# A change to a kernel

A Trainium2 kernel in raw Bass. Each change is traced through the code before it is run; then its result is given, and at the end why.

## The inputs

From the reference program:

~~~python
kernel_name = 'mk_flamingo_gated_d2_seqx_r8_35eef1'
~~~

The reference program's inputs, by name, type and shape:

~~~text
x: float32 [128, 64, 128]
ctx_1024: float32 [128, 64, 128]
g_xattn: float32 [2]
g_ffn: float32 [2]
L0_xattn_Wq: float32 [128, 128]
L0_xattn_bq: float32 [128]
L0_xattn_Wk: float32 [128, 128]
L0_xattn_bk: float32 [128]
L0_xattn_Wv: float32 [128, 128]
L0_xattn_bv: float32 [128]
L0_xattn_Wo: float32 [128, 128]
L0_xattn_bo: float32 [128]
L0_ffn_Wr: float32 [128, 8]
L0_ffn_br: float32 [8]
L0_ffn_W1: float32 [8, 128, 512]
L0_ffn_b1: float32 [8, 512]
L0_ffn_W2: float32 [8, 512, 128]
L0_ffn_b2: float32 [8, 128]
L0_ffn_gamma: float32 [128]
L0_ffn_beta: float32 [128]
L0_ffn_token_mask: int32 [4, 256]
L1_ffn_sim_matrix: float32 [128, 16]
L1_ffn_gates: float32 [16]
L1_ffn_q_proj: float32 [16, 128, 128]
L1_ffn_k_proj: float32 [16, 128, 128]
L1_ffn_v_proj: float32 [16, 128, 128]
L1_ffn_o_proj: float32 [16, 128, 128]
~~~

## The kernel

This version passes the check below. Parts that the changes do not touch are left out, as marked.

~~~python
from contextlib import ExitStack
import concourse.bass as bass
from concourse import mybir
ALU = mybir.AluOpType
ACT = mybir.ActivationFunctionType
F32 = mybir.dt.float32
BF16 = mybir.dt.bfloat16
I32 = mybir.dt.int32
U32 = mybir.dt.uint32
AX = mybir.AxisListType
P = 128
B, SEQ, DM = 128, 64, 128
N = B * SEQ
T = N // P
NH = 16
HD = DM // NH
SCALE = float(HD) ** -0.5
G = 4
E0, F0 = 8, 512
# ... lines 20 to 24 left out
EPS = 1e-5
BAND = 4
# ... lines 27 to 32 stand in the diff
C = 2
def build(nc, x, ctx_in, g_xattn, g_ffn, Wq, bq, Wk, bk, Wv, bv, Wo, bo, Wr, br, W1, b1, W2, b2,
          gamma, beta, token_mask, sim_matrix, gates, q_proj, k_proj, v_proj, o_proj, out):
    with ExitStack() as stack:
        def sb(name, shape, dt=F32):
            return stack.enter_context(nc.sbuf_tensor(name, shape, dt))
        def sem(name):
            return stack.enter_context(nc.semaphore(name))
        x_d = x.rearrange("b s d -> (b s) d").rearrange("(t p) d -> p t d", p=P)
        out_d = out.rearrange("b s d -> (b s) d").rearrange("(t p) d -> p t d", p=P)
# ... lines 43 to 50 left out
        before = sb("before", [P, P], BF16)
# ... lines 52 to 76 left out
        bv_sb = sb("bv_sb", [P, 2, DM])
        bo_sb = sb("bo_sb", [P, DM])
        br_sb = sb("br_sb", [P, E0])
# ... lines 80 to 82 left out
        tg = sb("tg", [P, 4])
        tgbo = sb("tgbo", [P, DM])
        xres = sb("xres", [P, T, DM])
        hres = sb("hres", [P, T, DM])
        stats = sb("stats", [P, 3, 6])
        mv = sb("mv", [P, 3, 2])
        veps = sb("veps", [P, 3])
        root = sb("root", [P, 3])
        squares = sb("squares", [P, 1])
        norm = sb("norm", [P, 1])
        xn = sb("xn", [P, DM])
# ... lines 94 to 98 left out
        vx = sb("vx", [P, 2, 2, G, 2, 2, W1COL])
        es = sb("es", [P, 2, G, 2, 2 * SEQ])
        mx = sb("mx", [P, NH])
        pT = sb("pT", [P, 2, G, P])
# ... lines 103 to 105 left out
        ytmp = sb("ytmp", [P, DM])
        hn = sb("hn", [P, DM])
        hT = sb("hT", [P, P])
        lg = sb("lg", [P, E0])
        mx8 = sb("mx8", [P, 8])
        ix8 = sb("ix8", [P, 8], U32)
        topv = sb("topv", [P, T, 2])
        topi = sb("topi", [P, T, 2])
# ... lines 114 to 170 left out
        rw = sb("rw", [P, T, E1])
# ... lines 172 to 188 left out
        result = sb("result", [P, 2, DM])
        psS = stack.enter_context(nc.psum_tensor("psS", [P, G, 512], F32))
        psT = stack.enter_context(nc.psum_tensor("psT", [P, 512], F32))
        psP = stack.enter_context(nc.psum_tensor("psP", [P, 512], F32))
        psR = stack.enter_context(nc.psum_tensor("psR", [P, 512], F32))
        psO = stack.enter_context(nc.psum_tensor("psO", [P, 512], F32))
        o_ps = psO[:, 0:NH * W1COL].rearrange("p (h w) -> p h w", w=W1COL)
        y_ps = psO[:, 272:400]
# ... lines 197 to 206 left out
        variances = sem("variances")
        roots = sem("roots")
        x_norm = sem("x_norm")
        xc_ps = sem("xc_ps")
        xc_sb = sem("xc_sb")
        proj = sem("proj")
        qx_w = sem("qx_w")
        kT_w = sem("kT_w")
        vx_w = sem("vx_w")
        scores = sem("scores")
        shifted = sem("shifted")
        probs = sem("probs")
        pT_ps = sem("pT_ps")
        pT_sb = sem("pT_sb")
        av = sem("av")
        o_norm = sem("o_norm")
        oT_p = sem("oT_p")
        oT_s = sem("oT_s")
        y_p = sem("y_p")
        y_s = sem("y_s")
        h_norm = sem("h_norm")
        h_kept = sem("h_kept")
        hT_p = sem("hT_p")
        hT_s = sem("hT_s")
        lg_p = sem("lg_p")
        lg_s = sem("lg_s")
        top = sem("top")
        top_kept = sem("top_kept")
# ... lines 235 to 263 left out
        rw_s = sem("rw_s")
        ewts = sem("ewts")
        xs_s = sem("xs_s")
        xsT_p = sem("xsT_p")
        xsT_s = sem("xsT_s")
        qkv_p = sem("qkv_p")
        qkv_s = sem("qkv_s")
# ... lines 271 to 279 left out
        ao_s = sem("ao_s")
        z_p = sem("z_p")
        z_s = sem("z_s")
        res_s = sem("res_s")
        res_out = [sem(f"res_out{j}") for j in range(2)]
# ... lines 285 to 290 left out
        def number(k, off):
            return off if k is None else k * 2 + off
        def tile(a, k, off):
            if k is None:
                return a[:, off]
            half = a[:, :, :].rearrange("p (k j) d -> p k j d", j=2)
            return half[:, bass.ds(k + off // 2, 1), off % 2, :].rearrange("p o d -> p (o d)")
# ... lines 298 to 303 stand in the diff
            hi -= (hi - lo + 1) % 2
            for s in range(first, lo):
                step(None, s)
            with engine.Fori(0, (hi - lo + 1) // 2) as k:
                for j in range(2):
                    step(k, lo + j)
            for s in range(hi + 1, last + 1):
                step(None, s)
# ... lines 312 to 323 left out
        def _(sp):
            for s in LOOPED:
                sp.sem_inc(s, C)
            for dst, src in LOADS:
                sp.dma_start(dst, src).then_inc(loads, 16)
# ... lines 329 to 358 left out
            with sp.Fori(0, E0 // 2) as k:
                for j in range(2):
                    sp.wait_ge(yrow_ps, k * (2 * XT) + C)
                    one = bass.ds(k, 1)
                    sp.dma_start(w1_sb[:, j, :], w1_d[one, j].rearrange("o c f -> (o c) f")).then_inc(w_in[j], 16)
                    sp.dma_start(w2_sb[:, j, :, :], w2_d[one, j].rearrange("o p f c -> (o p) f c")).then_inc(w_in[j], 16)
                    with nc.allow_non_contiguous_dma(reason="one bias per partition"):
                        sp.dma_start(b1_sb[:, j, :], b1_d[one, j].rearrange("o p f -> (o p) f")).then_inc(w_in[j], 16)
                    sp.dma_start(b2_sb[:, j, :], b2_d[one, j].rearrange("o q c -> (o q) c").broadcast_to([P, DM])).then_inc(w_in[j], 16)
                    for m in range(XT):
                        t = j * XT + m
                        if t >= 2:
                            sp.wait_ge(rT_ps, k * (2 * XT) + t - 1 + C)
                        else:
                            sp.wait_ge(rT_ps, k * (2 * XT) + C)
                        sp.dma_start(rows_in[:, t % 2, :, :], in_d[one, j, m].rearrange("o p r d -> (o p) r d")).then_inc(rows_in_s[t % 2], 16)
# ... lines 375 to 378 left out
            for s in rows_out_s:
                sp.wait_ge(s, 16 * XT * (E0 // 2) + C)
            def load_ctx2(k, off):
                i = number(k, off)
                after(sp, xc_ps, T + i - 1)
                sp.dma_start(ctok[:, off % 2, :], tile(ctx_d, k, off)).then_inc(ctx_s[off % 2], 16)
                after(sp, vx_w, 2 * T + i * 2 - 2)
                half = ctxdup_d.rearrange("s (k j) b d -> s k j b d", j=2)[:, :, off % 2]
# ... lines 387 to 399 stand in the diff
        def _(pool):
            steps = []
# ... lines 402 to 415 left out
            for h in range(2):
                rows = slice(h * SEQ, (h + 1) * SEQ)
# ... lines 418 to 424 left out
                           allow_small_or_imprecise_dtypes=True))
            make(pool.iota(caps[:, :], pattern=[[CAP, E0]], base=0, channel_multiplier=0,
# ... lines 427 to 444 stand in the diff
            with pool.Fori(0, T // RING) as k:
# ... lines 446 to 465 left out
            def step(k, off):
                n = number(k, off)
                after(pool, variances, T + 5 + n + 5)
                pool.tensor_tensor(root[:, :], veps[:, :], powr[:, 0:3], ALU.pow).then_inc(roots, 1)
                if k is not None or 0 <= off + 4 < T:
                    xt = tile(xres, k, off + 4)
                    after(pool, moe_n, n + 5)
                    pool.sem_inc(taken, 1)
                    pool.tensor_tensor(moen[:, :], moen[:, :], tggamma[:, :], ALU.mult)
                    pool.tensor_tensor(xt, xt, tgbeta[:, :], ALU.add).then_inc(x2_s, 1)
                    after(pool, x2_s, 2 * n + 9)
                    pool.sem_inc(taken, 1)
                    pool.tensor_tensor(xt, xt, moen[:, :], ALU.add).then_inc(x2_s, 1)
                if k is not None or 0 <= off < T:
                    after(pool, squares_s, n + 1)
                    after(pool, lg_s, T + n)
                    pool.tensor_tensor(norm[:, :], squares[:, :], powr[:, 0:1], ALU.pow).then_inc(norm_s, 1)
                    after(pool, h_norm, T + n + 1)
                    pool.sem_inc(taken, 1)
                    pool.tensor_copy(tile(hres, k, off), hn[:, :]).then_inc(h_kept, 1)
                if k is not None or 0 <= off + 6 < T:
                    fetch(k, off + 6)
# ... lines 488 to 492 left out
        def _(dve):
            dve.wait_ge(made, MADE)
            dve.wait_ge(loads, 16 * len(LOADS))
            dve.tensor_reduce(headmask4[:, :], ident[:, :].rearrange("p (g h d) -> p h g d", g=G, h=4),
                              AX.XY, ALU.add).then_inc(prep, 1)
            dve.wait_ge(prep, 1)
            for b in range(2):
                dve.tensor_copy(headmask[:, b, :, :], headmask4[:, :].unsqueeze(2).broadcast_to([P, 4, SEQ])).then_inc(prep, 1)
            dve.tensor_copy(ident_bf[:, :], ident[:, :]).then_inc(prep, 1)
            dve.tensor_copy(ones_bf[:, :], ones[:, :]).then_inc(prep, 1)
            dve.memset(vx[:, :, :, :, :, :, :], 0.0).then_inc(prep, 1)
            dve.wait_ge(prep, 6)
            for h in range(2):
                dve.memset(vx[h * SEQ:(h + 1) * SEQ, :, :, :, :, h, HD].rearrange("p u b g h -> p (u b g h)"), 1.0).then_inc(prep, 1)
            dve.wait_ge(tanhs, 1)
            dve.tensor_scalar(tgbo[:, :], bo_sb[:, :], tg[:, 0:1], None, ALU.mult).then_inc(prep, 1)
            dve.wait_ge(prep, 9)
            dve.tensor_copy(mx[:, 0:1], tg[:, 0:1]).then_inc(consts, 1)
            dve.memset(mv[:, :, :], 1.0)
# ... lines 512 to 522 stand in the diff
            def norm_heads():
                dve.reciprocal(rc[:, :], o_ps[:, :, HD])
                dve.drain()
                dve.tensor_tensor(osb[:, :, :], o_ps[:, :, 0:HD], rc[:, :].unsqueeze(2).broadcast_to([P, NH, HD]),
                                  ALU.mult).then_inc(o_norm, 1)
            def step(k, off):
                n = number(k, off)
# ... lines 530 to 536 stand in the diff
                    for b in range(2):
                        q = psP[:, b * SEQ:(b + 1) * SEQ].unsqueeze(1).broadcast_to([P, 4, SEQ])
# ... lines 539 to 598 stand in the diff
            dve.wait_ge(simprep, 3)
            dve.tensor_tensor(simn[:, :], sim_sb[:, :], simsq[:, :], ALU.mult)
            dve.wait_ge(tanhs, 2)
            dve.tensor_scalar(sig[:, :], sig[:, :], 1.0, None, ALU.add)
# ... lines 603 to 607 left out
            dve.wait_ge(top_kept, 2 * T + C)
            dve.tensor_tensor(dist[:, :], topv[:, :, 0], topv[:, :, 1], ALU.subtract).then_inc(routes_d, 1)
# ... lines 610 to 628 left out
            def count(op, against):
# ... lines 630 to 720 left out
            def add_bias(k, t):
# ... lines 722 to 724 left out
                dve.tensor_tensor(rows_out[:, t % 2, :, :], yb[t % 2][:, 0:2 * P].rearrange("p (r d) -> p r d", r=2),
                                  b2_sb[:, t // XT, :].unsqueeze(1).broadcast_to([P, 2, DM]), ALU.add).then_inc(yrow_sb, 1)
            with dve.Fori(0, E0 // 2) as k:
                for t in range(2 * XT):
# ... lines 729 to 736 left out
                        dve.wait_ge(w_in[t // XT], k * 64 + 64 + C)
# ... lines 738 to 744 stand in the diff
                if has(4):
                    gt = tile(gate, k, off + 4)
# ... lines 747 to 755 stand in the diff
                    after(dve, xc_ps, T + n + 3)
                    after(dve, scores, T + n + 2)
                    if has(3):
                        after(dve, x2_s, 2 * n + 8)
                    for b in range(2):
                        q = psP[:, b * SEQ:(b + 1) * SEQ].unsqueeze(1).broadcast_to([P, 4, SEQ])
                        dve.tensor_tensor(qx[:, b, :, :], q, headmask[:, b, :, :], ALU.mult).then_inc(qx_w, 1)
# ... lines 763 to 777 left out
                if has(-1):
                    dve.scalar_tensor_tensor(lgr[:, :], lg_ps, norm[:, 0:1], sig[:, :], ALU.mult, ALU.subtract).then_inc(lg_s, 1)
# ... lines 780 to 814 left out
                if has(4):
                    after(dve, x2_s, 2 * n + 8)
                    dve.tensor_scalar(moen[:, :], moe2[:, :], mv[:, 0, 0:1], root[:, 0:1], ALU.subtract, ALU.mult).then_inc(moe_n, 1)
                if has(0):
                    after(dve, hT_p, T + n)
                    after(dve, h_kept, T + n)
                    dve.tensor_scalar(hn[:, :], x3, mv[:, 2, 0:1], root[:, 2:3], ALU.subtract, ALU.mult).then_inc(h_norm, 1)
                if has(3):
                    after(dve, xc_ps, T + n + 3)
                    dve.tensor_scalar(xn[:, :], tile(xres, k, off + 3), mv[:, 1, 0:1], root[:, 1:2],
                                      ALU.subtract, ALU.mult).then_inc(x_norm, 1)
# ... lines 826 to 828 left out
                if has(0):
                    dve.tensor_tensor_reduce(hsq[:, :], hn[:, :], hn[:, :], 1.0, 1e-12, ALU.mult, ALU.add, squares[:, 0:1]).then_inc(squares_s, 1)
# ... lines 831 to 840 stand in the diff
                i = number(k, off)
                rwi = tile(rw, k, off)
                for c in range(4):
                    after(dve, z_p, i * 4 + c + 1)
                    dve.tensor_tensor(z[:, 4 * c:4 * c + 4, :], zb[c % 3][:, :].rearrange("p (e d) -> p e d", e=4),
                                      rwi[:, 4 * c:4 * c + 4].unsqueeze(2).broadcast_to([P, 4, DM]), ALU.mult).then_inc(z_s, 1)
                dve.drain()
                dve.tensor_reduce(zsum[:, :], z[:, :, :].rearrange("p e d -> p d e"), AX.X, ALU.add)
                dve.drain()
# ... lines 850 to 856 stand in the diff
                if has(-1):
                    after(dve, sc_p, n)
                    after(dve, pr_e, n - 1)
                    dve.scalar_tensor_tensor(sc[:, :], psT[:, 2 * P:3 * P], float(DM) ** -0.5, causal[:, :], ALU.mult, ALU.add)
                    dve.drain()
                    dve.tensor_reduce(scmax[:, :], sc[:, :], AX.X, ALU.max, negate=True).then_inc(sc_m, 1)
                if has(1):
                    weigh(k, off + 1)
                if has(-1):
                    after(dve, pr_e, n)
                    dve.reciprocal(screc[:, :], scsum[:, :])
                    dve.drain()
                    after(dve, prT_p, n - 1)
                    dve.tensor_scalar(prn[:, :], pr[:, :], screc[:, 0:1], None, ALU.mult).then_inc(pr_s, 1)
                if has(0):
                    after(dve, qkv_p, n + 1)
                    after(dve, ao_p, n - 1)
                    after(dve, qkT_p, n)
# ... lines 875 to 900 stand in the diff
                    after(act, oT_p, n)
                if has(-2):
                    after(act, hT_p, n - 1)
                if has(2):
                    after(act, proj, n + 2)
# ... lines 906 to 922 stand in the diff
                for t in range(2 * XT):
# ... lines 924 to 932 left out
                    for f in range(FB):
# ... lines 934 to 943 stand in the diff
                    after(act, hT_p, T + n)
                if has(2):
# ... lines 946 to 957 stand in the diff
                if has(2):
                    act.wait_ge(vdup_s[off % 2], (n + 2 - off % 2) * 16 + 32 + C)
                    after(act, av, T + n + 1)
                    for h in range(2):
                        rows = slice(h * SEQ, (h + 1) * SEQ)
# ... lines 963 to 974 stand in the diff
                if has(-1):
                    after(act, qkT_p, n)
                    act.copy(qkT[:, :], psT[:, 0:2 * P]).then_inc(qkT_s, 1)
                    after(act, sc_m, n)
                    after(act, pr_s, n - 1)
                    act.activation(pr[:, :], sc[:, :], ACT.Exp, bias=scmax[:, 0:1], accum_out=scsum[:, :]).then_inc(pr_e, 1)
                if has(1):
                    for c in range(2):
                        evacuate_shares(n + 1, (off + 1) % 2, c)
                if has(-1):
                    after(act, prT_p, n)
                    after(act, ao_p, n - 1)
                    act.copy(prT[:, :], psT[:, 3 * P:4 * P]).then_inc(prT_s, 1)
                if has(1):
                    evacuate_shares(n + 1, (off + 1) % 2, 2)
                if has(-1):
                    after(act, ao_p, n)
                    after(act, z_p, 4 * n - 4)
# ... lines 993 to 999 stand in the diff
            def score_products(start):
                for b in range(2):
                    for hj in range(2):
                        for g in range(G):
                            rows = slice(32 * g, 32 * g + 32)
                            m = pe.matmul(psS[:, g, (2 * b + hj) * SEQ:(2 * b + hj + 1) * SEQ],
# ... lines 1006 to 1014 stand in the diff
            def value_products(buffer):
                for b in range(2):
                    for g in range(G):
# ... lines 1018 to 1022 left out
                m.then_inc(av, 1)
            def step(k, off):
                n = number(k, off)
                def has(lag):
                    return k is not None or 0 <= off + lag < T
                if has(1):
                    after(pe, qx_w, 2 * n + 4)
# ... lines 1030 to 1035 stand in the diff
                if has(2):
                    after(pe, x_norm, n + 3)
                    pe.transpose(psT[:, 0:P], xn[:, :], ident[:, :])
                    pe.wait_ge(ctx_s[off % 2], (n + 2 - off % 2) * 8 + 16 + C)
                    pe.transpose(psT[:, P:2 * P], ctok[:, off % 2, :], ident[:, :]).then_inc(xc_ps, 1)
                if has(-1):
                    after(pe, o_norm, n)
                    pe.transpose(psT[:, 2 * P:3 * P], osb[:, :, :].rearrange("p h d -> p (h d)"), ident[:, :]).then_inc(oT_p, 1)
                if has(-2):
# ... lines 1045 to 1051 stand in the diff
                    after(pe, kT_w, n + 2)
                    after(pe, vx_w, 2 * n + 4)
                    pe.matmul(psP[:, 0:P], wq_sb[:, :], xT[:, :], start=True, stop=True)
                    pe.matmul(psP[:, P:2 * P], wk_sb[:, :], cT[:, :, 0, :], start=True, stop=True)
# ... lines 1056 to 1063 stand in the diff
                if has(-1):
                    after(pe, oT_s, n)
                    pe.matmul(y_ps, oT[:, :], wo_sb[:, :], start=True, stop=True).then_inc(y_p, 1)
                if has(-2):
                    after(pe, hT_s, n - 1)
                    pe.matmul(psO[:, 400:400 + E0], hT[:, :], wr_sb[:, :], start=True, stop=True).then_inc(lg_p, 1)
                if has(0):
# ... lines 1071 to 1077 stand in the diff
                pe.wait_ge(searched, n + 1 + C)
                pe.matmul(psP[:, 0:E0], ones_bf[:, :], counts[:, :], start=True, stop=True).then_inc(counted, 1)
            pe.wait_ge(searched, 33 + C)
            pe.matmul(psP[:, 0:E0], ones_bf[:, :], counts[:, :], start=True, stop=True).then_inc(counted, 1)
            for r in range(2):
# ... lines 1083 to 1085 left out
                pe.matmul(psR[:, :], ones_bf[:, :], f, start=True, stop=True).then_inc(counted, 1)
# ... lines 1087 to 1100 left out
            with pe.Fori(0, E0 // 2) as k:
                for t in range(2 * XT):
# ... lines 1103 to 1120 left out
                                      w1_sb[:, t // XT, f * P:(f + 1) * P], rowsT[:, t % 2, :], start=True, stop=True)
                    m.then_inc(hid_ps, 1)
# ... lines 1123 to 1132 stand in the diff
                    after(pe, shifted, T + n + 1)
# ... lines 1134 to 1139 stand in the diff
                    pe.wait_ge(ctx_s[off % 2], 8 * T + (n + 2 - off % 2) * 8 + 16 + C)
                    pe.transpose(psT[:, 0:P], ctok[:, off % 2, :], ident[:, :])
                    after(pe, x_norm, T + n + 3)
                    after(pe, qx_w, 2 * T + 2 * n + 4)
                    pe.transpose(psP[:, 0:P], xn[:, :], ident[:, :]).then_inc(xc_ps, 1)
                if has(-1):
# ... lines 1146 to 1153 stand in the diff
                    after(pe, hT_s, T + n)
                    pe.matmul(lg_ps, hT[:, :], simn[:, :], start=True, stop=True).then_inc(lg_p, 1)
                if has(0):
# ... lines 1157 to 1163 stand in the diff
                for e in range(4 * c, 4 * c + 4):
                    m = pe.transpose(psS[:, c % 2, (e % 4) * P:(e % 4 + 1) * P], xs[:, e, :], ident[:, :])
                m.then_inc(xsT_p, 1)
            def project(n, buffer, c):
                if c == 0:
                    after(pe, qkv_s, n - 1)
                after(pe, xsT_s, n * 4 + c + 1)
                for e in range(4 * c, 4 * c + 4):
                    m = pe.matmul(pq[buffer][:, 0:3 * DM], xsT[:, buffer, e, :], wqkv[:, e, :], start=(e == 0), stop=(e == E1 - 1))
                if c == 3:
                    m.then_inc(qkv_p, 1)
            def out_products(n, c):
                after(pe, ao_s, n + 1)
# ... lines 1177 to 1188 stand in the diff
                    after(pe, prT_s, n - 1)
                    pe.transpose(psT[:, 0:P], qkv[:, o, 0:P], ident[:, :])
                    pe.transpose(psT[:, P:2 * P], qkv[:, o, P:2 * P], ident[:, :]).then_inc(qkT_p, 1)
                if has(0):
                    project(n, b, 0)
                if has(-1):
                    after(pe, qkT_s, n)
# ... lines 1196 to 1201 stand in the diff
                if has(-1):
# ... lines 1203 to 1223 stand in the diff
        'L1_ffn_q_proj', 'L1_ffn_k_proj', 'L1_ffn_v_proj', 'L1_ffn_o_proj']
_OUTS = [((128, 64, 128), 'float32')]
# ... lines 1226 to 1243 left out
~~~

## The check

Each version is built for the chip and then run in the instruction-level simulator with its race detector on. The run must end, and the outputs must be finite and agree with the reference within bounds. A version can fail by a data race, a semaphore race, a deadlock, NaN or inf, wrong values, a read of memory that it has not written, or a refusal by the build. The simulator fills memory that was never written with NaN and refuses most reads of bytes that still belong to an earlier tile.

## Change 1, to the kernel above

~~~diff
--- before.py
+++ after.py
@@ -27,6 +27,7 @@
 NEG = -1.0e30
 LOWEST = -3.0e38
 SATURATED = 16.635532
+E_LAG = 2
 RING = 8
 SKIP = 1 << 20
 W1COL = HD + 1
@@ -298,6 +299,8 @@
         def after(engine, semaphore, count):
             if not isinstance(count, int) or count > 0:
                 engine.wait_ge(semaphore, count + C)
+        def upto(count, total):
+            return min(count, total) if isinstance(count, int) else count
         def run_steps(engine, first, last, before, behind, step):
             lo = -before
             hi = T - 1 - behind
@@ -387,13 +390,13 @@
                 src = half[:, off // 2] if k is None else half[:, bass.ds(k + off // 2, 1)].rearrange("s o b d -> s (o b) d")
                 for h in range(2):
                     sp.dma_start(vdup[h * SEQ:(h + 1) * SEQ, off % 2, :, :], src).then_inc(vdup_s[off % 2], 16)
-            with sp.Fori(0, T // 2) as k:
-                for j in range(2):
-                    load_ctx2(k, j)
-            with sp.Fori(0, T // 2) as k:
-                for j in range(2):
-                    after(sp, res_s, number(k, j) + 1)
-                    sp.dma_start(tile(out_d, k, j), result[:, j, :]).then_inc(res_out[j], 16)
+            def step(k, off):
+                if k is not None or 0 <= off + 3 < T:
+                    load_ctx2(k, off + 3)
+                if k is not None or 0 <= off - 4 < T:
+                    after(sp, res_s, number(k, off) - 3)
+                    sp.dma_start(tile(out_d, k, off - 4), result[:, off % 2, :]).then_inc(res_out[off % 2], 16)
+            run_steps(sp, -3, T + 3, -4, 3, step)
             for s in res_out:
                 sp.wait_ge(s, 16 * (T // 2) + C)
         @block.gpsimd
@@ -427,18 +430,18 @@
                            allow_small_or_imprecise_dtypes=True))
             def step(k, off):
                 n = number(k, off)
-                after(pool, variances, n + 4)
+                after(pool, variances, n + 3)
                 pool.tensor_tensor(root[:, 0:2], veps[:, 0:2], powr[:, 0:2], ALU.pow).then_inc(roots, 1)
-                if k is not None or 0 <= off - 1 < T:
-                    after(pool, h_norm, n)
+                if k is not None or 0 <= off - 3 < T:
+                    after(pool, top, 2 * n - 4)
                     pool.sem_inc(taken, 1)
-                    pool.tensor_copy(tile(hres, k, off - 1), hn[:, :]).then_inc(h_kept, 1)
+                    pool.tensor_copy(tile(topv, k, off - 3), mx8[:, 0:2]).then_inc(top_kept, 1)
+                    pool.tensor_copy(tile(topi, k, off - 3), ix8[:, 0:2]).then_inc(top_kept, 1)
                 if k is not None or 0 <= off - 2 < T:
-                    after(pool, top, 2 * n - 2)
+                    after(pool, h_norm, n - 1)
                     pool.sem_inc(taken, 1)
-                    pool.tensor_copy(tile(topv, k, off - 2), mx8[:, 0:2]).then_inc(top_kept, 1)
-                    pool.tensor_copy(tile(topi, k, off - 2), ix8[:, 0:2]).then_inc(top_kept, 1)
-            run_steps(pool, -3, T + 1, -2, 3, step)
+                    pool.tensor_copy(tile(hres, k, off - 2), hn[:, :]).then_inc(h_kept, 1)
+            run_steps(pool, -2, T + 2, -3, 2, step)
             pool.wait_ge(simprep, 2)
             pool.tensor_tensor(simsq[:, :], simsq[:, :], powr[:, 0:E1], ALU.pow).then_inc(simprep, 1)
             pool.wait_ge(zeroed, 16 * (ROWS // P // 16))
@@ -512,11 +515,11 @@
             dve.memset(veps[:, :], 1.0)
             dve.drain()
             s4 = psS[:, :, 0:2 * P].rearrange("p g (a k) -> p g a k", k=SEQ)
-            def shift_scores(done, i, buffer):
-                after(dve, scores, done + i + 1)
+            def maxima(i):
+                after(dve, scores, i + 1)
                 dve.tensor_reduce(mx[:, :].rearrange("p (g a) -> p g a", g=G), s4, AX.X, ALU.max)
-                dve.drain()
-                after(dve, pT_ps, 2 * (done + i) - 2)
+            def shift_scores(i, buffer):
+                after(dve, pT_ps, 2 * i - 2)
                 dve.tensor_tensor(es[:, buffer].rearrange("p g b (a k) -> p g (b a) k", k=SEQ), s4,
                                   mx[:, :].rearrange("p (g a) -> p g a", g=G).unsqueeze(3).broadcast_to([P, G, 4, SEQ]),
                                   ALU.subtract).then_inc(shifted, 1)
@@ -530,7 +533,62 @@
                 def has(lag):
                     return k is not None or 0 <= off + lag < T
                 if has(1):
-                    shift_scores(0, n + 1, (off + 1) % 2)
+                    after(dve, proj, n + 2)
+                    for h in range(2):
+                        rows = slice(h * SEQ, (h + 1) * SEQ)
+                        v = psP[rows, 2 * P:4 * P].rearrange("p (b g j h d) -> p (b g) j h d", b=2, g=G, j=2, h=2)[:, :, h, :, :]
+                        bvv = bv_sb[rows, :, :].rearrange("p b (g j h d) -> p (b g) j h d", g=G, j=2, h=2)[:, :, h, :, :]
+                        after(dve, av, n)
+                        dst = vx[rows, (off + 1) % 2, :, :, :, h, 0:HD].rearrange("p b g h d -> p (b g) h d")
+                        dve.tensor_tensor(dst, v, bvv, ALU.add).then_inc(vx_w, 1)
+                if has(-1):
+                    after(dve, av, n)
+                if has(-2):
+                    after(dve, y_p, n - 1)
+                if has(-3):
+                    after(dve, lg_p, n - 2)
+                if has(-1):
+                    after(dve, oT_p, n - 1)
+                    norm_heads()
+                if has(-2):
+                    dve.scalar_tensor_tensor(ytmp[:, :], y_ps, tg[:, 0:1], tgbo[:, :], ALU.mult, ALU.add).then_inc(y_s, 1)
+                if has(-3):
+                    after(dve, top_kept, 2 * n - 6)
+                    dve.tensor_tensor(lg[:, :], psO[:, 400:400 + E0], br_sb[:, :], ALU.add).then_inc(lg_s, 1)
+                dve.drain()
+                if has(-2):
+                    x1 = tile(xres, k, off - 2)
+                    dve.tensor_tensor(x1, x1, ytmp[:, :], ALU.add)
+                if has(2):
+                    dve.bn_stats(stats[:, 0, :], tile(xres, k, off + 2))
+                if has(-3):
+                    dve.max(mx8[:, :], lg[:, :]).then_inc(top, 1)
+                dve.drain()
+                if has(-2):
+                    dve.bn_stats(stats[:, 1, :], x1)
+                if has(2):
+                    dve.bn_aggr(mv[:, 0, :], stats[:, 0, :])
+                if has(-3):
+                    dve.max_index(ix8[:, :], mx8[:, :], lg[:, :]).then_inc(top, 1)
+                dve.drain()
+                if has(-2):
+                    dve.bn_aggr(mv[:, 1, :], stats[:, 1, :])
+                    dve.drain()
+                dve.tensor_scalar(veps[:, 0:2], mv[:, 0:2, 1], EPS, None, ALU.add).then_inc(variances, 1)
+                if has(1):
+                    maxima(n + 1)
+                after(dve, roots, n + 3)
+                if has(2):
+                    after(dve, xc_ps, n + 2)
+                    dve.tensor_scalar(xn[:, :], tile(xres, k, off + 2), mv[:, 0, 0:1], root[:, 0:1],
+                                      ALU.subtract, ALU.mult).then_inc(x_norm, 1)
+                if has(-2):
+                    after(dve, hT_p, n - 2)
+                    after(dve, h_kept, n - 2)
+                    dve.tensor_scalar(hn[:, :], x1, mv[:, 1, 0:1], root[:, 1:2], ALU.subtract, ALU.mult).then_inc(h_norm, 1)
+                dve.drain()
+                if has(1):
+                    shift_scores(n + 1, (off + 1) % 2)
                 if has(2):
                     after(dve, proj, n + 3)
                     after(dve, scores, n + 2)
@@ -539,60 +597,10 @@
                         dve.scalar_tensor_tensor(qx[:, b, :, :], q, bq_sb[:, 0:1], headmask[:, b, :, :],
                                                  ALU.add, ALU.mult).then_inc(qx_w, 1)
                     dve.tensor_scalar(kT[:, :], psP[:, P:2 * P], bk_sb[:, 0:1], None, ALU.add).then_inc(kT_w, 1)
-                if has(0):
-                    after(dve, av, n + 1)
-                if has(-1):
-                    after(dve, y_p, n)
-                if has(-2):
-                    after(dve, lg_p, n - 1)
-                if has(0):
-                    after(dve, oT_p, n)
-                    norm_heads()
-                if has(-1):
-                    dve.scalar_tensor_tensor(ytmp[:, :], y_ps, tg[:, 0:1], tgbo[:, :], ALU.mult, ALU.add).then_inc(y_s, 1)
-                if has(-2):
-                    after(dve, top_kept, 2 * n - 4)
-                    dve.tensor_tensor(lg[:, :], psO[:, 400:400 + E0], br_sb[:, :], ALU.add).then_inc(lg_s, 1)
-                if has(2):
-                    for h in range(2):
-                        rows = slice(h * SEQ, (h + 1) * SEQ)
-                        v = psP[rows, 2 * P:4 * P].rearrange("p (b g j h d) -> p (b g) j h d", b=2, g=G, j=2, h=2)[:, :, h, :, :]
-                        bvv = bv_sb[rows, :, :].rearrange("p b (g j h d) -> p (b g) j h d", g=G, j=2, h=2)[:, :, h, :, :]
-                        dst = vx[rows, off % 2, :, :, :, h, 0:HD].rearrange("p b g h d -> p (b g) h d")
-                        dve.tensor_tensor(dst, v, bvv, ALU.add).then_inc(vx_w, 1)
-                dve.drain()
-                if has(-1):
-                    x1 = tile(xres, k, off - 1)
-                    dve.tensor_tensor(x1, x1, ytmp[:, :], ALU.add)
-                if has(3):
-                    dve.bn_stats(stats[:, 0, :], tile(xres, k, off + 3))
-                if has(-2):
-                    dve.max(mx8[:, :], lg[:, :]).then_inc(top, 1)
-                dve.drain()
-                if has(-1):
-                    dve.bn_stats(stats[:, 1, :], x1)
-                if has(3):
-                    dve.bn_aggr(mv[:, 0, :], stats[:, 0, :])
-                if has(-2):
-                    dve.max_index(ix8[:, :], mx8[:, :], lg[:, :]).then_inc(top, 1)
-                dve.drain()
-                if has(-1):
-                    dve.bn_aggr(mv[:, 1, :], stats[:, 1, :])
-                    dve.drain()
-                dve.tensor_scalar(veps[:, 0:2], mv[:, 0:2, 1], EPS, None, ALU.add).then_inc(variances, 1)
-                after(dve, roots, n + 4)
-                if has(3):
-                    after(dve, xc_ps, n + 3)
-                    dve.tensor_scalar(xn[:, :], tile(xres, k, off + 3), mv[:, 0, 0:1], root[:, 0:1],
-                                      ALU.subtract, ALU.mult).then_inc(x_norm, 1)
-                if has(-1):
-                    after(dve, hT_p, n - 1)
-                    after(dve, h_kept, n - 1)
-                    dve.tensor_scalar(hn[:, :], x1, mv[:, 1, 0:1], root[:, 1:2], ALU.subtract, ALU.mult).then_inc(h_norm, 1)
-                if k is None and off == 0:
+                if k is None and off == 1:
                     dve.wait_ge(x_in, 32)
             dve.wait_ge(x_in, 16)
-            run_steps(dve, -3, T + 1, -2, 3, step)
+            run_steps(dve, -2, T + 2, -3, 2, step)
             dve.tensor_tensor(simsq[:, :], sim_sb[:, :], sim_sb[:, :], ALU.mult).then_inc(simprep, 1)
             dve.wait_ge(counted, 1 + C)
             dve.tensor_scalar(simsq[:, :], psT[:, 0:E1], 1e-12, None, ALU.add).then_inc(simprep, 1)
@@ -738,7 +746,7 @@
                     if t >= 1:
                         add_bias(k, t - 1)
                 add_bias(k, 2 * XT - 1)
-            def step(k, off):
+            def attend_band(k, off):
                 n = number(k, off)
                 def has(lag):
                     return k is not None or 0 <= off + lag < T
@@ -747,9 +755,10 @@
                     dve.wait_ge(fetched_s[off % 2], (n + 4 - off % 2) * 16 + 32)
                     dve.scalar_tensor_tensor(moe[:, :], fetched[:, off % 2, 0, :], gt[:, 0:1], tile(hres, k, off + 4), ALU.mult, ALU.add)
                 if has(1):
-                    shift_scores(T, n + 1, (off + 1) % 2)
-                else:
-                    dve.drain()
+                    maxima(T + n + 1)
+                dve.drain()
+                if has(1):
+                    shift_scores(T + n + 1, (off + 1) % 2)
                 if has(4):
                     dve.scalar_tensor_tensor(moe2[:, :], fetched[:, off % 2, 1, :], gt[:, 1:2], moe[:, :], ALU.mult, ALU.add).then_inc(merged, 1)
                 if has(2):
@@ -831,10 +840,10 @@
                 dve.drain()
                 if has(-1):
                     dve.tensor_scalar(tile(rw, k, off - 1), gpr[:, :], grec[:, 0:1], None, ALU.mult).then_inc(rw_s, 1)
-            run_steps(dve, -4, T + 1, -2, 6, step)
             def weigh(k, off):
                 i = number(k, off)
                 after(dve, xsT_p, i * 4)
+                after(dve, h_kept, T + i + 1)
                 dve.tensor_tensor(xs[:, :, :], tile(hres, k, off).unsqueeze(1).broadcast_to([P, E1, DM]),
                                   tile(rw, k, off).unsqueeze(2).broadcast_to([P, E1, DM]), ALU.mult).then_inc(xs_s, 1)
             def combine(k, off):
@@ -850,7 +859,7 @@
                 dve.wait_ge(res_out[off % 2], (i - off % 2) * 8 + C)
                 dve.scalar_tensor_tensor(result[:, off % 2, :], zsum[:, :], tg[:, 3:4], tile(xres, k, off),
                                          ALU.mult, ALU.add).then_inc(res_s, 1)
-            def step(k, off):
+            def attend_experts(k, off):
                 n = number(k, off)
                 def has(lag):
                     return k is not None or 0 <= off + lag < T
@@ -875,26 +884,32 @@
                     dve.tensor_copy(qkv[:, off % 2, :], pq[off % 2][:, 0:3 * DM]).then_inc(qkv_s, 1)
                 if has(-1):
                     combine(k, off - 1)
-            run_steps(dve, -1, T + 1, -2, 1, step)
+            def step(k, off):
+                if k is not None or off <= T + 1:
+                    attend_band(k, off)
+                if k is not None or off >= 1:
+                    attend_experts(k, off - E_LAG)
+            run_steps(dve, -4, T + 3, -3, 6, step)
         @block.scalar
         def _(act):
             act.wait_ge(loads, 16 * len(LOADS))
             act.activation(tg[:, :], g_sb[:, :], ACT.Tanh).then_inc(tanhs, 1)
             act.activation(sig[:, :], sig[:, :], ACT.Exp, scale=-1.0).then_inc(tanhs, 1)
             act.wait_ge(consts, 1)
-            def evacuate_probs(done, i):
-                for b in range(2):
-                    after(act, pT_ps, 2 * (done + i) + b + 1)
-                    after(act, av, done + i)
-                    act.copy(pT[:, b].rearrange("p g k -> p (g k)"), psR[:, :]).then_inc(pT_sb, 1)
-            def exponentials(done, i, buffer):
-                after(act, shifted, done + i + 1)
+            def evacuate_probs(i, b):
+                after(act, pT_ps, 2 * i + b + 1)
+                after(act, av, i)
+                act.copy(pT[:, b].rearrange("p g k -> p (g k)"), psR[:, :]).then_inc(pT_sb, 1)
+            def exponentials(i, buffer):
+                after(act, shifted, i + 1)
                 e = es[:, buffer].rearrange("p g b k -> p (g b k)")
                 act.activation(e, e, ACT.Exp, scale=SCALE).then_inc(probs, 1)
             def step(k, off):
                 n = number(k, off)
                 def has(lag):
                     return k is not None or 0 <= off + lag < T
+                if has(0):
+                    evacuate_probs(n, 0)
                 if has(2):
                     after(act, xc_ps, n + 3)
                 if has(-1):
@@ -906,17 +921,17 @@
                     act.copy(xT[:, :], psT[:, 0:P]).then_inc(xc_sb, 1)
                     act.copy(cT[:, :, :, :], psT[:, P:2 * P].rearrange("p (b k) -> p b k", b=2).unsqueeze(2)
                              .broadcast_to([P, 2, 2, SEQ])).then_inc(xc_sb, 1)
-                if has(0):
-                    evacuate_probs(0, n)
                 if has(-1):
                     after(act, y_p, n - 1)
                     act.copy(oT[:, :], psT[:, 2 * P:3 * P]).then_inc(oT_s, 1)
                 if has(-2):
                     after(act, lg_p, n - 2)
                     act.copy(hT[:, :], psT[:, 3 * P:4 * P]).then_inc(hT_s, 1)
-                if has(1):
-                    exponentials(0, n + 1, (off + 1) % 2)
-            run_steps(act, -3, T + 1, -2, 3, step)
+                if has(0):
+                    evacuate_probs(n, 1)
+                if has(1):
+                    exponentials(n + 1, (off + 1) % 2)
+            run_steps(act, -2, T + 1, -2, 3, step)
             act.wait_ge(routes_d, 1)
             act.activation(gexp[:, 1, :], dist[:, :], ACT.Exp, scale=-1.0).then_inc(gexp_s, 1)
             with act.Fori(0, E0 // 2) as k:
@@ -934,10 +949,12 @@
                         m = act.activation(hidT[:, t % 2, f, :], psS[:, 2 * (t % 2) + f // 2, (f % 2) * 256:(f % 2) * 256 + 256],
                                            ACT.Gelu, bias=b1_sb[:, j, f:f + 1])
                     m.then_inc(hid_sb, 1)
-            def step(k, off):
+            def attend_band(k, off):
                 n = number(k, off)
                 def has(lag):
                     return k is not None or 0 <= off + lag < T
+                if has(0):
+                    evacuate_probs(T + n, 0)
                 if has(2):
                     after(act, xc_ps, T + n + 3)
                 if has(-1):
@@ -946,12 +963,12 @@
                     after(act, scores, T + n + 2)
                     act.copy(kT[:, :], psT[:, 0:P]).then_inc(kT_w, 1)
                 if has(0):
-                    evacuate_probs(T, n)
+                    evacuate_probs(T + n, 1)
                 if has(-1):
                     after(act, lg_p, T + n - 1)
                     act.copy(hT[:, :], psT[:, 3 * P:4 * P]).then_inc(hT_s, 1)
                 if has(1):
-                    exponentials(T, n + 1, (off + 1) % 2)
+                    exponentials(T + n + 1, (off + 1) % 2)
                 if has(-1):
                     after(act, g_in, n)
                     act.activation(gex[:, :], relu[:, :], ACT.Exp, bias=nomax[:, 0:1]).then_inc(g_ex, 1)
@@ -963,12 +980,11 @@
                         v = vdup[rows, off % 2, :, :].rearrange("p b (g j h d) -> p (b g) j h d", g=G, j=2, h=2)[:, :, h, :, :]
                         dst = vx[rows, off % 2, :, :, :, h, 0:HD].rearrange("p b g h d -> p (b g) h d")
                         act.copy(dst, v).then_inc(vx_w, 1)
-            run_steps(act, -4, T + 1, -2, 6, step)
             def evacuate_shares(n, buffer, c):
                 after(act, xsT_p, n * 4 + c + 1)
                 after(act, qkv_p, n - 1)
                 act.copy(xsT[:, buffer, 4 * c:4 * c + 4, :].rearrange("p e t -> p (e t)"), psS[:, c % 2, :]).then_inc(xsT_s, 1)
-            def step(k, off):
+            def attend_experts(k, off):
                 n = number(k, off)
                 def has(lag):
                     return k is not None or 0 <= off + lag < T
@@ -993,7 +1009,12 @@
                     act.copy(aoT[:, :], psT[:, 0:P]).then_inc(ao_s, 1)
                 if has(1):
                     evacuate_shares(n + 1, (off + 1) % 2, 3)
-            run_steps(act, -1, T + 1, -2, 1, step)
+            def step(k, off):
+                if k is not None or off <= T + 1:
+                    attend_band(k, off)
+                if k is not None or off >= 1:
+                    attend_experts(k, off - E_LAG)
+            run_steps(act, -4, T + 3, -3, 6, step)
         @block.tensor
         def _(pe):
             pe.wait_ge(consts, 1)
@@ -1006,9 +1027,9 @@
                                           qx[rows, b, 2 * hj:2 * hj + 2, :], kT[rows, b * SEQ:(b + 1) * SEQ],
                                           start=start, stop=True, skip_group_check=not start)
                 m.then_inc(scores, 1)
-            def turn_probs(done, i, buffer, b):
-                after(pe, probs, done + i + 1)
-                after(pe, pT_sb, 2 * (done + i) + b)
+            def turn_probs(i, buffer, b):
+                after(pe, probs, i + 1)
+                after(pe, pT_sb, 2 * i + b)
                 for g in range(G):
                     m = pe.transpose(psR[:, g * P:(g + 1) * P], es[:, buffer, g, b, :], ident[:, :])
                 m.then_inc(pT_ps, 1)
@@ -1030,6 +1051,8 @@
                     after(pe, kT_w, n + 2)
                     after(pe, shifted, n + 1)
                     score_products(True)
+                if has(0):
+                    turn_probs(n, off % 2, 0)
                 after(pe, xc_sb, min(2 * T, 2 * n + 4) if k is None else 2 * n + 4)
                 after(pe, oT_s, n - 1)
                 after(pe, hT_s, n - 2)
@@ -1045,7 +1068,7 @@
                     after(pe, h_norm, n - 1)
                     pe.transpose(psT[:, 3 * P:4 * P], hn[:, :], ident[:, :]).then_inc(hT_p, 1)
                 if has(0):
-                    turn_probs(0, n, off % 2, 0)
+                    turn_probs(n, off % 2, 1)
                 if has(2):
                     after(pe, xc_sb, 2 * n + 6)
                     after(pe, qx_w, 2 * n + 4)
@@ -1056,8 +1079,6 @@
                     for b in range(2):
                         m = pe.matmul(psP[:, (2 + b) * P:(3 + b) * P], cT[:, b, :, :], wv_sb[:, :], start=True, stop=True)
                     m.then_inc(proj, 1)
-                if has(0):
-                    turn_probs(0, n, off % 2, 1)
                 after(pe, o_norm, min(T, n) if k is None else n)
                 after(pe, y_s, n - 1)
                 after(pe, lg_s, n - 2)
@@ -1071,7 +1092,7 @@
                     after(pe, pT_sb, 2 * n + 2)
                     after(pe, vx_w, 2 * n + 2)
                     value_products(off % 2)
-            run_steps(pe, -3, T + 1, -2, 3, step)
+            run_steps(pe, -2, T + 1, -2, 3, step)
             pe.wait_ge(simprep, 1)
             pe.matmul(psT[:, 0:E1], ones[:, :], simsq[:, :], start=True, stop=True).then_inc(counted, 1)
             with pe.Fori(0, 32) as n:
@@ -1123,10 +1144,12 @@
                     if t >= 1:
                         expert_out_rows(k, t - 1)
                 expert_out_rows(k, 2 * XT - 1)
-            def step(k, off):
+            def attend_band(k, off):
                 n = number(k, off)
                 def has(lag):
                     return k is not None or 0 <= off + lag < T
+                after(pe, xsT_s, upto(4 * n - 4, 4 * T))
+                after(pe, qkv_s, upto(n - 2, T))
                 if has(1):
                     after(pe, qx_w, 2 * T + 2 * n + 4)
                     after(pe, kT_w, T + n + 2)
@@ -1134,6 +1157,10 @@
                     for g in range(G):
                         pe.matmul(psS[:, g, 0:2 * P], ident_bf[:, :], band4[:, :, :], start=True, stop=True, skip_group_check=True)
                     score_products(False)
+                after(pe, z_s, upto(4 * n - 12, 4 * T))
+                after(pe, ao_s, upto(n - 3, T))
+                if has(0):
+                    turn_probs(T + n, off % 2, 0)
                 after(pe, kT_w, min(2 * T, T + n + 2) if k is None else T + n + 2)
                 after(pe, hT_s, T + n - 1)
                 if has(2):
@@ -1146,8 +1173,7 @@
                     after(pe, h_norm, T + n)
                     pe.transpose(psT[:, 3 * P:4 * P], hn[:, :], ident[:, :]).then_inc(hT_p, 1)
                 if has(0):
-                    turn_probs(T, n, off % 2, 0)
-                    turn_probs(T, n, off % 2, 1)
+                    turn_probs(T + n, off % 2, 1)
                 after(pe, o_norm, min(2 * T, T + n) if k is None else T + n)
                 after(pe, lg_s, T + n - 1)
                 if has(-1):
@@ -1157,7 +1183,6 @@
                     after(pe, pT_sb, 2 * T + 2 * n + 2)
                     after(pe, vx_w, 2 * T + 2 * n + 2)
                     value_products(off % 2)
-            run_steps(pe, -4, T + 1, -2, 6, step)
             def turn_shares(n, c):
                 after(pe, xs_s, n + 1)
                 after(pe, xsT_s, n * 4 + c - 1)
@@ -1177,12 +1202,16 @@
                 if c % 3 == 0:
                     after(pe, z_s, n * 4 + c // 3)
                 pe.matmul(zb[c % 3][:, :], aoT[:, :], wo1[:, 4 * c:4 * c + 4, :], start=True, stop=True).then_inc(z_p, 1)
-            def step(k, off):
+            def attend_experts(k, off):
                 n = number(k, off)
                 b = off % 2
                 o = 1 - b
+                d = n + E_LAG
                 def has(lag):
                     return k is not None or 0 <= off + lag < T
+                after(pe, shifted, upto(T + d + 2, 2 * T))
+                after(pe, kT_w, upto(T + d + 3, 2 * T))
+                after(pe, hT_s, upto(T + d, 2 * T))
                 if has(-1):
                     after(pe, qkv_s, n)
                     after(pe, ao_s, n - 1)
@@ -1196,6 +1225,7 @@
                     pe.matmul(psT[:, 2 * P:3 * P], qkT[:, 0:P], qkT[:, P:2 * P], start=True, stop=True).then_inc(sc_p, 1)
                 if has(0):
                     project(n, b, 1)
+                    project(n, b, 2)
                 if has(1):
                     turn_shares(n + 1, 0)
                     turn_shares(n + 1, 1)
@@ -1203,21 +1233,28 @@
                     after(pe, pr_s, n)
                     pe.transpose(psT[:, 3 * P:4 * P], prn[:, :], ident[:, :]).then_inc(prT_p, 1)
                 if has(0):
-                    project(n, b, 2)
+                    project(n, b, 3)
                 if has(1):
                     turn_shares(n + 1, 2)
                 if has(-1):
                     after(pe, prT_s, n)
                     pe.matmul(psT[:, 0:P], qkv[:, o, 2 * P:3 * P], prT[:, :], start=True, stop=True).then_inc(ao_p, 1)
-                if has(0):
-                    project(n, b, 3)
                 if has(1):
                     turn_shares(n + 1, 3)
+                after(pe, qx_w, upto(2 * T + 2 * d + 6, 4 * T))
+                after(pe, pT_sb, upto(2 * T + 2 * d + 2, 4 * T))
+                after(pe, o_norm, upto(T + d + 1, 2 * T))
+                after(pe, lg_s, upto(T + d, 2 * T))
                 if has(-1):
                     for c in range(4):
                         out_products(n - 1, c)
             pe.wait_ge(ewts, 64)
-            run_steps(pe, -1, T + 1, -2, 1, step)
+            def step(k, off):
+                if k is not None or off <= T + 1:
+                    attend_band(k, off)
+                if k is not None or off >= 1:
+                    attend_experts(k, off - E_LAG)
+            run_steps(pe, -4, T + 3, -3, 6, step)
 _INS = ['x', 'ctx_1024', 'g_xattn', 'g_ffn', 'L0_xattn_Wq', 'L0_xattn_bq', 'L0_xattn_Wk', 'L0_xattn_bk', 'L0_xattn_Wv',
         'L0_xattn_bv', 'L0_xattn_Wo', 'L0_xattn_bo', 'L0_ffn_Wr', 'L0_ffn_br', 'L0_ffn_W1', 'L0_ffn_b1', 'L0_ffn_W2',
         'L0_ffn_b2', 'L0_ffn_gamma', 'L0_ffn_beta', 'L0_ffn_token_mask', 'L1_ffn_sim_matrix', 'L1_ffn_gates',
~~~

### Trace

1. Hunks in the diff's order.
   - `E_LAG = 2` and `upto` are new.
   - sp: context loads and result stores are merged into one stepped loop (`vdup_s`, `ctx_s`, `res_out`).
   - pool, layer 0: starts at -2; `top` copies now trail by 3 and `hres` copies by 2.
   - dve, layer 0: split into `maxima` and `shift_scores`. The `vx` write moves to tile n+1, head norm to n-1, residual to n-2 and routing to n-3. The `x_in` wait moves to off 1.
   - dve, layer 1: `attend_band` and `attend_experts` run in one loop with lag 2. `weigh` gains an `h_kept` wait. Buffers are `rw`, `hres`, `xs` and `mx`.
   - act: `evacuate_probs` is split by b; the layer 1 loops are merged.
   - pe: `turn_probs` moves (psR); the layer 1 loops are merged with `upto` waits for psS, psT, psR, psO and others; `project` chunks are reordered.

2. T is 128*64/128 = 64. Does layer 0 still progress? At step n, dve first waits `proj` n+2, which pe gives at step n-1. It writes `vx` for tile n+1 behind `av` n, and pe ended step n-1 with that. It then runs `norm_heads` for tile n-1, again on `av` n. pe at step n scores tile n+1 after `qx_w` 2n+4, given by dve at step n-1, and after `shifted` n+1. Its projection waits `x_norm` n+3 and `vx_w` 2n+4, both from dve step n before `shift_scores`. dve waits `pT_ps` 2n before shifting tile n+1, and that is pe's step n-1 product. No cycle appears.

3. Pool counts in layer 0: dve's first step, -2, gives `variances` 1, and pool at -2 waits for -2+3 = 1. At pool step 3, `top` 2 covers tile 0, whose `max` and `max_index` dve issues at its step 3 before `variances`. At pool step 2, `h_norm` 1 is tile 0's `hn` from dve step 2. dve's next `hn`, at step 3, waits `h_kept` 1. At the last step, 66, dve routes tile 63 and pool copies it. The numbers meet.

4. `x_in`: formerly off 0 with `bn_stats` on off+3 = 3 preceded the wait for 32. Now off 1 with off+2 = 3 does, so the same tiles fall before it.

5. `mx` in the split: `maxima` writes `mx`, and in both layers a `dve.drain()` stands between it and `shift_scores`. In layer 0 the drain follows `hn`; in layer 1 it stands directly after `maxima`. Closed.

6. sp merged: step off loads tile off+3 and stores tile off-4, result slot off % 2, the same parity as off-4. The store waits `res_s` n-3, which is tile n-4 finished. dve at merged step n runs `combine` for n-3, and its `res_out` wait needs the tile n-5 store, which sp issued one step earlier. The load at step n waits `xc_ps` T + n+2, tile n+1, from band step n-1. No cycle is visible.

7. Does the merged layer 1 loop keep producer before consumer inside dve? `run_steps(dve, -4, T + 3, -3, 6, step)` sets lo to 3, so steps -4 to 2 are unrolled with k None. Each calls `attend_band(k, off)`, then from off 1 `attend_experts(k, off - E_LAG)`. The band part ends:
   `dve.drain()` / `if has(-1): dve.tensor_scalar(tile(rw, k, off - 1), gpr[:, :], grec[:, 0:1], ...).then_inc(rw_s, 1)`.
   At step n it writes `rw` tile n-1. The expert part has off n-2 and calls `weigh(k, off + 1)`, again tile n-1, which reads `tile(rw, k, off)`. Formerly the whole band loop had finished first; now write and read of one tile fall in one step.

8. Steady trip, n = 10: the band writes `rw[9]`. The expert part (off 8) has(-1), so it issues `sc`, then `dve.drain()`, then the `scmax` reduction, then `weigh(9)`. The drain lies after the `rw` write, so this trip is ordered.

9. First trips. At off 1 the band has(-1) with 0 <= 0, so `rw[0]` is written as the last dve instruction of the band. `attend_experts` then gets off -1. Its has(-1) tests -2 and fails, so `sc`, the drain and the reduction are skipped. has(1) tests 0 and holds, so `weigh(None, 0)` is next. Its waits are `after(dve, xsT_p, 0)`, which emits nothing for a count of 0, and `after(dve, h_kept, T + 1)`. Then `tensor_tensor` reads `rw[0]`. Does `h_kept` T+1 cover the `rw[0]` write?

10. Pool increments `h_kept` to T+1 in its step 0, after `h_norm` T+1 from dve's step 0. At off 1 the band's own has(0) branch already waits `h_kept` T+n = T+1 before writing `hn`, so the later wait repeats a value passed before `rw[0]` was written. It says nothing about that write. `rw_s` is incremented by the write, but neither `weigh` nor the printed expert lines up to it wait on `rw_s`. The line numbers of the hunks leave no hidden line between the write and the read.

11. At off 2 the expert off is 0. has(-1) tests -1 and fails, and `weigh(1)` reads `rw[1]` just after its write. Its waits are `xsT_p` 4, tile 0's share transposes on pe, and `h_kept` T+2, already met in the band. Neither depends on `rw[1]`. From off 3 the drain is present.

12. Does dve's queue order suffice? The Trainium skill's VectorE page says the pipeline flush after an op does not make a same-engine read-after-write safe, and that a semaphore or an intervening op is what removes the stale read. Here the two instructions are neighbours on the datapath; only the `h_kept` wait, on an unrelated producer, lies between. The kernel itself puts a drain or wait between such pairs elsewhere, as in `norm_heads`.

13. pe's merged waits, briefly: in band step n, `xsT_s` 4n-4 covers tiles up to n-2, evacuated in expert step n-3. `z_s` 4n-12 covers tiles up to n-4, whose out products come in expert step n-4+2, merged step n-1 (out tile = off-1-... = n-4), and dve combines tile n-4 at merged step n-1. The expert-side `shifted` T+n+2 is given by dve in band step n before its expert part. No cycle shows. The bank map of `pq`, `zb` and `lg_ps` is in lines left out.

14. Weighing: the layer 0 counts and the printed merged waits hold. The unordered write and read of `rw[0]` at off 1 and `rw[1]` at off 2 exist on every run, since both steps are always unrolled. The race detector should report this before any value is compared. The forecast is a data race in SBUF.

Verdict before the run: it fails with a data race (chance of passing: 7 in 100).

### Result

The version failed with a data race.

~~~text
RaceCondition: Single-core race (core 0)
READ(rw) without proper synchronization with prior op WRITE(rw) which is DVE instruction #1947, but this READ is only synchronized with DVE instructions through #1946.
Prior Instruction I-2130 : DVE TensorScalarPtr out=[dt.float32@rw_set:[[1024, 128], [1, 16]]] in=[dt.float32@gpr_set:[[16, 128], [1, 16]], dt.float32@grec_set:[[1, 128], [1, 1]]] op0=AluOpType.mult reverse0=False op1=AluOpType.bypass reverse1=False apply_transpose=False is_tensor_scalar_addr=False is_scalar_tensor_tensor=False is_tensor_tensor_scan=False negate_second_output=False  update:S[rw_s]++1
Current Instruction I-2132 : DVE TensorTensor wait:S[h_kept]>=67 out=[dt.float32@arena_set:[[6144, 128], [1, 2048]]] in=[dt.float32@hres_set:[[8192, 128], [0, 16], [1, 128]], dt.float32@rw_set:[[1024, 128], [1, 16], [0, 128]]] op=AluOpType.mult  update:S[xs_s]++1
~~~

## Trying a fix

Steps 9 and 10 found this fault. DVE #1947, I-2130, writes `rw[0]`; I-2132 in `weigh` reads it, synchronized only through #1946. Its `h_kept` wait for 67 is T + 1 + C. A `dve.drain()` inside `weigh` also covers `rw[1]`, the case of step 11.

~~~diff
--- before.py
+++ after.py
@@ -845,4 +845,5 @@
                 after(dve, xsT_p, i * 4)
                 after(dve, h_kept, T + i + 1)
+                dve.drain()
                 dve.tensor_tensor(xs[:, :, :], tile(hres, k, off).unsqueeze(1).broadcast_to([P, E1, DM]),
                                   tile(rw, k, off).unsqueeze(2).broadcast_to([P, E1, DM]), ALU.mult).then_inc(xs_s, 1)
~~~

The drain stands between the `rw` write and the read in `weigh` at off 1, at off 2 and in every later step, so the reported pair is ordered. It changes no semaphore count and takes no space. The remaining risk is a fault hidden behind this one: `xs` lies in `arena`, whose sharing is in left-out lines, and the merged PSUM waits have not yet run to the end. The recounted waits favour a pass. Chance of passing: 77 in 100.

The patched version passed the check.

The run confirms that a drain in `weigh` closes the `rw` pair; the patched version was not run on a chip. It cures the fault but adds more order than needed. From off 3 to off T, the last step that calls `weigh`, the drain before the `scmax` reduction already separates write and read, so there the new drain only adds an order between that reduction and the product.

## Why change 1 failed

The deciding rule is that queue order on VectorE does not protect a read after a write. It comes from the message and the Trainium skill's VectorE page, which measured stale reads on trn2, so a chip can be harmed too (not run). The printed operands start at partition 0, which gives no sign that the read is held. Before the change, the drains of later band steps lay between the two instructions.

The trace in hindsight. The forecast was right. Step 9 decided it, with steps 10 and 12.

Step 13 is false where it puts the out products of tile n-4 in "expert step n-4+2". `out_products(n - 1, c)` gives tile n-4 at expert step n-3, which is merged step n-1; expert step n-4+2 would be merged step n.

The bank doubt left open in step 13 is settled for the simulator by the patched version, not for a chip. The pair named at off 2 has the same shape; the message shows only off 1, and the patch covers both.

To carry over. When two loops on one engine are merged with a lag, walk the unrolled first and last trips and check whether what orders a write before its new nearby read, a drain or a wait that covers the write, sits inside a condition that is false there.
